# A change to a kernel

A Trainium2 kernel in raw Bass. Each change is traced through the code before it is run; then its result is given, and at the end why.

## The inputs

The reference program's inputs, by name, type and shape:

~~~text
x: float32 [8, 256, 128]
itok_B_0_2: int32 [8]
fside_Bx8_0: float32 [8, 8]
condB_sharedgateprob: float32 [8]
L0_cond_W1: float32 [128, 32]
L0_cond_b1: float32 [32]
L0_cond_v: float32 [32]
L0_ffn_ln1_g: float32 [128]
L0_ffn_ln1_b: float32 [128]
L0_ffn_w1: float32 [512, 128]
L0_ffn_b1: float32 [512]
L0_ffn_ln2_g: float32 [512]
L0_ffn_ln2_b: float32 [512]
L0_ffn_w2: float32 [128, 512]
L0_ffn_b2: float32 [128]
L1_cond_Wg: float32 [8, 128, 512]
L1_cond_Wu: float32 [8, 128, 512]
L1_cond_Wd: float32 [8, 512, 128]
L1_cond_Sg: float32 [128, 512]
L1_cond_Su: float32 [128, 512]
L1_cond_Sd: float32 [512, 128]
L1_ffn_w_gate: int32 [384, 128]
L1_ffn_w_up: int32 [384, 128]
L1_ffn_w_down: int32 [128, 384]
~~~

## The kernel

This version passes the check below. Parts that the changes do not touch are left out, as marked.

~~~python
from contextlib import ExitStack
import concourse.bass as bass
from concourse import mybir
F32 = mybir.dt.float32
F32R = mybir.dt.float32r
BF16 = mybir.dt.bfloat16
I32 = mybir.dt.int32
ALU = mybir.AluOpType
ACT = mybir.ActivationFunctionType
AX_X = mybir.AxisListType.X
P = 128
NEG = -1e30
LO = 32
# ... lines 14 to 16 left out
ROUND = 12582912.0
# ... lines 18 to 44 left out
LAG = 5
LAST_LAG = 3
# ... lines 47 to 61 stand in the diff
    eng.wait_ge(sem, value)
def build(nc, x, itok, fside, sgate, c_w1, c_b1, c_v, ln1_g, ln1_b, w1, b1, ln2_g, ln2_b, w2, b2,
          Wg, Wu, Wd, Sg, Su, Sd, w_gate, w_up, w_down, out):
    B, S, D = x.shape
    A = c_w1.shape[1]
    H = w1.shape[0]
    E, _, F = Wg.shape
    H1 = w_gate.shape[0]
    NX = E + 1
    NB = 2
    TT = NB * S
    NBLK = TT // P
    LB = S // P
    NT = B * S // TT
    FC = F // P
    HC = H // P
    GC = H1 // P
# ... lines 79 to 101 left out
        earlier = [q for q in FIRST_OF if BANK[q] == BANK[k] and FIRST_OF[q] < FIRST_OF[k]]
        return max(earlier, key=FIRST_OF.get) if earlier else None
# ... lines 104 to 124 left out
    with ExitStack() as ctx:
        def sb(name, shape, dt=F32):
            return ctx.enter_context(nc.sbuf_tensor(name, shape, dt))
        def psum(name, shape, dt=F32):
            return ctx.enter_context(nc.psum_tensor(name, shape, dt))
        def sem(name):
            return ctx.enter_context(nc.semaphore(name))
        gate_ps = psum("gate_ps", [P, 2, TT])
        up_ps = psum("up_ps", [P, 2, TT])
        down_ps = psum("down_ps", [P, 2, TT])
        bank_a = psum("bank_a", [P, 512])
        bank_b = psum("bank_b", [P, 512])
# ... lines 137 to 140 left out
        w1q = sb("w1q", [P, H], BF16)
        w2q = sb("w2q", [P, HC, D], BF16)
        cw1 = sb("cw1", [P, A])
# ... lines 144 to 151 left out
        b1_bc = sb("b1_bc", [P, H])
        g2_bc = sb("g2_bc", [P, H])
        be2_bc = sb("be2_bc", [P, H])
        b2_bc = sb("b2_bc", [P, D])
# ... lines 156 to 159 left out
        ident = sb("ident", [P, P])
# ... lines 161 to 163 left out
        neg_ident = sb("neg_ident", [P, P], F32R)
        ones = sb("ones", [P, P])
        half = sb("half", [P, NBLK])
        magic = sb("magic", [P, 2])
        cnt_base = sb("cnt_base", [P, 3, LB])
        itok_f = sb("itok_f", [P, B])
        kind_all = sb("kind_all", [P, 3, B])
        cnt_all = sb("cnt_all", [P, B, LB])
        cnt_tmp = sb("cnt_tmp", [P, B, LB])
# ... lines 173 to 176 left out
        wscale = sb("wscale", [P, 2])
# ... lines 178 to 185 left out
        itok_r = sb("itok_r", [NB, 1], I32)
# ... lines 187 to 194 left out
        a1 = sb("a1", [P, NBLK])
        lnx = sb("lnx", [P, NBLK, D])
# ... lines 197 to 202 stand in the diff
        mrow = hid[0:NB, 0, 0:S]
        cmax = hid[0:NB, 0, S:2 * S]
        pT = hid[:, 2:4, :].rearrange("p b (l j) -> p b l j", l=LB)
# ... lines 206 to 213 left out
        q1T = q2[:, 1, :]
# ... lines 215 to 217 left out
        xT_hi = sb("xT_hi", [P, TT], F32R)
        xT_lo = sb("xT_lo", [P, TT], F32R)
        w12 = x1_all[:, NBLK:3 * NBLK, :].rearrange("p (n c) d -> p n (c d)", n=2)
        silu = sb("silu", [P, 3, TT])
        wf_raw = silu[:, :, 0:H1]
# ... lines 223 to 234 stand in the diff
        kinds_in = sem("kinds_in")
        ln1_in = sem("ln1_in")
        w12_in = sem("w12_in")
        wf_in = sem("wf_in")
        first_in = sem("first_in")
# ... lines 240 to 245 stand in the diff
        wqT_ok = sem("wqT_ok")
        wqT_read = sem("wqT_read")
# ... lines 248 to 255 left out
        itok_in = sem("itok_in")
# ... lines 257 to 272 left out
        neg_ok = sem("neg_ok")
# ... lines 274 to 285 left out
        am1_step = sem("am1_step")
        q1_ok = sem("q1_ok")
# ... lines 288 to 293 stand in the diff
        bns2_ok = sem("bns2_ok")
        mv2_ok = sem("mv2_ok")
# ... lines 296 to 340 left out
        def ffn0_bank(t, j):
            return (bank_a, bank_a, gate_ps[:, 1, :], down_ps[:, 0, :])[j] if t == 0 else bank_a
        def turn_bank(t, j):
            return down_ps[:, 1, :] if t == 0 and j % 2 else bank_b[:, :]
        def x1T_bank(t, j=0):
            return up_ps[:, 0 if j == NBLK - 1 else 1, :] if t == 0 else bank_b[:, :]
        def half_cols(h):
# ... lines 348 to 353 stand in the diff
        def last_turn_bank(i):
            return (bank_a[:, 0:S], gate_ps[:, (CHUNKS - 2) % 2, 0:S])[i]
        block = ctx.enter_context(nc.Block())
        def expert_dma(eng, e, part):
            st = stage[:, e % 2, part * F:(part + 1) * F]
            src = ((Wg, Wu, Wd)[part][e] if e < E else (Sg, Su, Sd)[part])
            if part == 2:
                st, src = st.rearrange("p (c d) -> p c d", c=FC), src.rearrange("(c p) d -> p c d", p=P)
            eng.dma_start(st, src).then_inc(raw_in[e % 2][part], 16)
# ... lines 363 to 366 left out
        def _(sp):
            def store_rows(rows, done):
                sp.wait_ge(out_ok, done)
                sp.dma_start(out_tiles[:, rows, :], x1_all[:, rows, :]).then_inc(stored, 16)
            def store_tile(t):
                store_rows(slice(t * NBLK, (t + 1) * NBLK), t + 1)
            def load_tile(t):
                sp.wait_ge(x1_ok, NBLK * t)
                sp.wait_ge(bar_ok, t)
                sp.dma_start(xin[:, :, 0:D], x_tiles[:, t * NBLK:(t + 1) * NBLK, :]).then_inc(x_in, 16)
                sp.dma_start(itok_r[:, :], itok[t * NB:(t + 1) * NB].rearrange("(b o) -> b o", o=1))\
                    .then_inc(itok_in, 16)
# ... lines 379 to 388 stand in the diff
            for n, wsrc in enumerate((w_gate, w_up)):
                sp.dma_start(wf_raw[:, n, :].bitcast(I32).rearrange("p (c d) -> p c d", c=GC),
                             wsrc.rearrange("(c p) d -> p c d", p=P)).then_inc(wf_in, 16)
# ... lines 392 to 399 stand in the diff
                sp.dma_start(dst[:, :], src.partition_broadcast(P)).then_inc(small_in, 16)
            for e in range(2, NX):
                for part in range(3):
                    expert_split(sp, e - 2, part + 1)
                    expert_dma(sp, e, part)
                if e == EXPERTS_BEFORE + 1:
# ... lines 406 to 412 left out
            sp.wait_ge(stored, 16 * (NT + 1))
# ... lines 414 to 416 left out
        def _(pool):
            pool.memset(half[:, :], -0.5).then_inc(const_ok, 1)
            pool.memset(magic[:, 0:1], ROUND)
            pool.memset(magic[:, 1:2], -ROUND)
            pool.memset(ident[:, :], 0.0).then_inc(const_ok, 1)
            pool.memset(ident_bf[:, :], 0.0).then_inc(const_ok, 1)
            pool.memset(neg_f32, 0.0).then_inc(const_ok, 1)
            pool.memset(ones[:, :], 1.0).then_inc(const_ok, 1)
            pool.memset(xin[:, :, D:D + 1], 1.0).then_inc(const_ok, 1)
            pool.wait_ge(const_ok, 6)
            for m in (ident, ident_bf):
                pool.affine_select(out=m[:, :], in_=m[:, :], compare_op=ALU.not_equal, fill=1.0, base=0,
                                   pattern=[[-1, P]], channel_multiplier=1).then_inc(const_ok, 1)
# ... lines 430 to 450 left out
            def layer0(slot, t):
                if slot == 1:
                    at_least(pool, itok_in, 16 * t + 16)
                    at_least(pool, mrow_ok, t)
                    pool.tensor_copy(kind_r[:, 2:3], itok_r[:, :]).then_inc(bar_step, 1)
# ... lines 456 to 466 left out
                    pool.tensor_scalar(bar_r[:, 2:3], kind_r[:, 3:4], NEG, None, ALU.mult).then_inc(bar_ok, 1)
# ... lines 468 to 474 left out
                if slot == 11:
                    pool.wait_ge(v1_step, 2 * t + 2)
                    at_least(pool, ln1_ok, t)
                    pool.tensor_tensor(a1[:, :], v1[:, 1, :], half[:, :], ALU.pow).then_inc(a1_ok, 1)
                if slot == (14 if t == 0 else XB_SLOT):
                    at_least(pool, pool_ok, NB * t + NB)
                    pool.tensor_tensor(xb, xb, b2_bc[:, :].unsqueeze(1).to_broadcast([P, NBLK, D]), ALU.add)\
# ... lines 482 to 488 stand in the diff
                    at_least(pool, ln2_ok, NBLK * t)
                    for i in range(2):
                        pair = slice(2 * i, 2 * i + 2)
                        pool.wait_ge(v2_ok, 2 * t + i + 1)
                        pool.tensor_tensor(a2[:, pair], v2[:, pair], half[:, pair], ALU.pow).then_inc(a2_ok, 1)
# ... lines 494 to 499 stand in the diff
            def low(g):
                pool.wait_ge(hi_ok, g + 1)
                pool.tensor_tensor(h_lo[:, g % RING, :], prod[:, g % 3, :], h_hi[:, g % RING, :].bitcast(F32),
                                   ALU.subtract).then_inc(lo_pool_ok, 1)
            def tile(t, ahead):
                for pos in range(len(SEQ[t])):
# ... lines 506 to 508 left out
                    if ahead is not None:
                        for slot in slots_at(t, pos):
# ... lines 511 to 519 stand in the diff
            for g in range(BASE[NT] - 1, CHUNKS):
                if not by_dve(g):
                    low(g)
        @block.scalar
        def _(act):
            def split_high(e, part):
# ... lines 526 to 531 stand in the diff
                    .then_inc(wlo_ok, 1)
            def layer0(slot, t):
                if slot == 1:
# ... lines 535 to 539 left out
                    else:
                        act.wait_ge(xaT_ok, t + 2)
                        act.activation(xT[:, :], bank_a[:, :], ACT.Copy).then_inc(xT_ok, 1)
                if slot == 3:
                    act.wait_ge(attn_ok, t + 1)
                    act.activation(tanhT, bank_b[:, 0:P], ACT.Tanh, bias=bv_all[:, 0:1]).then_inc(tanh_ok, 1)
                if slot == 4 and t == 0:
                    act.wait_ge(prefix_ok, 1)
                    act.wait_ge(bar_ok, 1)
                    act.activation(mrow, pmax[:, 1:S + 1], ACT.Identity, bias=bar_r[:, 0:1]).then_inc(barred_ok, 1)
                    act.wait_ge(scol_ps, 1)
                    act.activation(scol[:, :], bank_a[:, 0:NBLK], ACT.Copy).then_inc(scol_ok, 1)
                if slot == 8:
                    act.wait_ge(scol_ok, t + 1)
                    for b in range(NB):
                        bank = (bank_a, bank_b)[b]
                        act.wait_ge(diff_ok, NB * t + b + 1)
                        for l in range(LB):
                            ins = act.activation(pT[:, b, l, :], bank[:, l * S:(l + 1) * S], ACT.Exp,
                                                 bias=scol[:, b * LB + l:b * LB + l + 1])
                        ins.then_inc(p_ok, 1)
                if slot in Q1_SLOT and not (t == 0 and slot == Q1_SLOT[1]):
                    half_rows = range(NBLK // 2) if t > 0 and slot == Q1_SLOT[0] else range(NBLK // 2, NBLK)
                    act.wait_ge(am1_step, 3 * t + 3)
                    for j in half_rows:
                        ins = act.activation(lnx[:, j, :], lnx[:, j, :], ACT.Identity, bias=magic[:, 0:1],
                                             scale=am1[:, 2, j:j + 1])
                    ins.then_inc(q1f_ok, 1)
                if slot == Q1_SLOT[1] and t > 0:
                    act.wait_ge(q1f_ok, 2 * t + 1)
                    at_least(act, q2ps_ok, NBLK * t)
                    act.activation(q1[:, :, :], lnx[:, :, :], ACT.Identity, bias=magic[:, 1:2]).then_inc(q1_ok, 1)
# ... lines 572 to 587 stand in the diff
                        act.activation(hid[:, j, :], hid[:, j, :], ACT.Identity, bias=magic[:, 0:1],
                                       scale=am2[:, 2, j:j + 1]).then_inc(q2f_ok, 1)
                        if t > 0:
                            act.wait_ge(q2f_ok, NBLK * t + j + 1)
                            at_least(act, q2ps_ok, NBLK * (t - 1) + j + 1)
# ... lines 593 to 602 left out
                if slot == 37 and t == 0:
                    act.wait_ge(x1T_first_ps, 1)
                    act.activation(xT_hi[:, first_cols], x1T_bank(0)[:, first_cols], ACT.Copy).then_inc(xhi_first_ok, 1)
                if slot == END:
# ... lines 607 to 609 left out
                    act.activation(xT_hi[:, cols], x1T_bank(t, NBLK - 1)[:, cols], ACT.Copy).then_inc(xhi_ok, 1)
            def high(g):
                act.wait_ge(prod_ok, g + 1)
                at_least(act, down_ok, g - RING + 1)
                act.activation(h_hi[:, g % RING, :], prod[:, g % 3, :], ACT.Copy).then_inc(hi_ok, 1)
# ... lines 615 to 636 left out
            def tile(t, ahead):
                for pos in range(len(SEQ[t])):
# ... lines 639 to 651 left out
                    if t == 0 and pos in SPLIT_FIRST:
                        split_high(*SPLIT_FIRST[pos])
                if ahead is not None:
# ... lines 655 to 676 stand in the diff
                    split_high(n // 3, n % 3)
                if slot == 22:
                    act.wait_ge(wfT_ok, 3)
                    for n in range(3):
                        ins = act.activation(wf[:, n, :], ffn1_ps[n], ACT.Copy)
# ... lines 682 to 695 left out
        def _(dve):
            def kinds():
                dve.wait_ge(kinds_in, 16)
                dve.tensor_copy(itok_f[:, :], itok_bc[:, :]).then_inc(scal_ok, 2)
                dve.wait_ge(scal_ok, 2)
                for k in range(2):
                    dve.tensor_scalar(kind_all[:, k, :], itok_f[:, :], float(k), None, ALU.is_equal)\
                        .then_inc(scal_ok, 1)
                dve.wait_ge(scal_ok, 4)
                dve.tensor_scalar(kind_all[:, 2, :], kind_all[:, 0, :], -1.0, 1.0, ALU.mult, ALU.add)\
                    .then_inc(scal_ok, 1)
                dve.wait_ge(scal_ok, 5)
# ... lines 708 to 713 stand in the diff
                    .then_inc(wide_ok, 1)
                dve.tensor_copy(repeat[:, :].rearrange("p (j a) -> p j a", j=NBLK),
                                ident[0:A, 0:A].unsqueeze(1).to_broadcast([A, NBLK, A])).then_inc(wide_ok, 1)
                dve.wait_ge(cw_in, 16)
                dve.wait_ge(wide_ok, 3)
                dve.tensor_copy(cw1_wide[:, :].rearrange("p (j c) -> p j c", j=NBLK)[:, :, 0:A],
                                cw1[:, :].unsqueeze(1).to_broadcast([P, NBLK, A])).then_inc(wide_ok, 1)
            def repeated_small():
                dve.wait_ge(bv_ps, 1)
                dve.tensor_copy(bv_all[:, :], down_ps[:, 0, 0:2]).then_inc(wide_ok, 1)
                dve.wait_ge(wide_ok, 5)
                dve.tensor_scalar(v_all[:, :, :].rearrange("p b l -> p (b l)"), own_block[:, :], bv_all[:, 1:2], None,
                                  ALU.mult).then_inc(wide_ok, 1)
            def first_kind_id():
                dve.wait_ge(const_ok, 9)
                dve.wait_ge(scal_ok, 6)
                for b in range(NB):
                    for k in range(3):
# ... lines 732 to 760 stand in the diff
                    .then_inc(wsum_ok, 1)
            def quantise_weights():
                dve.wait_ge(wsum_ok, 3)
                dve.tensor_scalar(wdeq[:, :], down_ps[:, 1, 0:2], 1.0 / (H * D), CLIP_EPS, ALU.mult, ALU.max)\
                    .then_inc(wmean_ok, 1)
                dve.wait_ge(wmean_ok, 1)
                dve.reciprocal(wscale[:, :], wdeq[:, :]).then_inc(wmean_ok, 1)
                dve.wait_ge(wmean_ok, 2)
                raw = w12
                for n in range(2):
                    dve.tensor_scalar(raw[:, n, :], raw[:, n, :], wscale[:, n:n + 1], 1.0, ALU.mult, ALU.min)\
                        .then_inc(wmean_ok, 1)
# ... lines 773 to 783 stand in the diff
                    dve.wait_ge(fills_ok, 3)
                    srow = bank_b[0:NB, 0:S]
# ... lines 786 to 789 left out
                if slot == 5:
                    dve.wait_ge(bar_ok, t + 1)
                    dve.wait_ge(prefix_ok, t + 1)
                    if t > 0:
                        dve.wait_ge(scol_ps, t + 1)
                        dve.tensor_copy(scol[:, :], bank_a[:, 0:NBLK]).then_inc(scol_ok, 1)
                        dve.wait_ge(diff_ok, NB * t)
                        dve.tensor_scalar(mrow, pmax[:, 1:S + 1], bar_r[:, 0:1], None, ALU.add).then_inc(barred_ok, 1)
                    dve.wait_ge(scan_ok, t + 1)
                    dve.tensor_tensor(cmax, pmax[:, 0:S], smax[:, 2:S + 2], ALU.max).then_inc(max_step, 1)
                if slot == 6:
                    dve.wait_ge(barred_ok, t + 1)
                    dve.scalar_tensor_tensor(out=mrow, in0=smax[:, 1:S + 1], scalar=bar_r[:, 1:2],
                                             in1=mrow, op0=ALU.add, op1=ALU.max).then_inc(max_step, 1)
                    dve.wait_ge(max_step, 2 * t + 2)
                    dve.wait_ge(neg_ok, 3)
# ... lines 806 to 812 left out
                pooled = [(bank_a, bank_b)[j // LB][:, (j % LB) * (D + 1):(j % LB + 1) * (D + 1)]
                          for j in range(NBLK)]
                if slot == 10:
                    for b in range(NB):
                        dve.wait_ge(pool_ok, NB * t + b + 1)
# ... lines 818 to 824 stand in the diff
                            (bank_a, bank_b)[b][:, 0:LB * (D + 1)].rearrange("p (j c) -> p j c", j=LB)[:, :, D:D + 1],
                            cnt_all[:, t * NB + b, :].unsqueeze(2), ALU.mult)
                    ins.then_inc(den_step, 1)
                    dve.wait_ge(den_step, t + 1)
                    dve.scalar_tensor_tensor(out=v1[:, 0, :], in0=den[:, :], scalar=LN_EPS, in1=den[:, :],
                                             op0=ALU.mult, op1=ALU.mult).then_inc(v1_step, 1)
                if slot == 11:
# ... lines 832 to 838 left out
                    dve.tensor_tensor(v1[:, 1, :], mv[:, :, 1], v1[:, 0, :], ALU.add).then_inc(v1_step, 1)
# ... lines 840 to 853 left out
                if slot == 13:
# ... lines 855 to 859 left out
                    dve.tensor_scalar(am1[:, 1, :], am1[:, 0, :], CLIP_EPS, 1.0 / QMAX, ALU.max, ALU.mult)\
                        .then_inc(am1_step, 1)
                    dve.wait_ge(am1_step, 3 * t + 2)
# ... lines 863 to 878 stand in the diff
                    if slot == GELU_SLOT:
                        pair = range(2 * i, 2 * i + 2)
                        for j in pair:
                            dve.wait_ge(gelu_ok, NBLK * t + j + 1)
                            ins = dve.bn_stats(stats2[:, j, :], hid[:, j, :])
# ... lines 884 to 898 left out
                for j in range(NBLK):
                    if slot == (FIRST_NORM if t == 0 else NORM_SLOT)[j]:
# ... lines 901 to 903 left out
                        dve.scalar_tensor_tensor(out=hid[:, j, :], in0=hid[:, j, :], scalar=a2[:, j:j + 1],
                                                 in1=be2_bc[:, :], op0=ALU.mult, op1=ALU.add).then_inc(ln2_ok, 1)
# ... lines 906 to 969 left out
            def output(t):
                dve.wait_ge(fps_ok, t + 1)
                dve.wait_ge(x1kept, t + 1)
                rows = x1_all[:, t * NBLK:(t + 1) * NBLK, :]
                dve.tensor_tensor(rows, bank_b[:, :].rearrange("p (j d) -> p j d", j=NBLK), rows, ALU.add)\
                    .then_inc(out_ok, 1)
            def last_output():
                dve.wait_ge(x1kept, NT)
                for i in range(2):
                    dve.wait_ge(fps_ok, NT + i)
                    rows = x1_all[:, last_rows(i), :]
# ... lines 981 to 1009 left out
            for slot in range(END + 1):
                if slot == 0:
# ... lines 1012 to 1014 left out
                    kinds()
                    repeated_small()
# ... lines 1017 to 1030 stand in the diff
                tile(t, t + 1 if t + 1 < NT else None)
            low(BASE[NT] - 1)
            multiply(BASE[NT])
# ... lines 1034 to 1041 left out
        def _(pe):
            def repeat_small():
                pe.wait_ge(first_in, 16 * 2)
                pe.wait_ge(wide_ok, 3)
                pe.matmul(down_ps[:, 0, 0:2], repeat[:, :], bv[:, :], start=True, stop=True).then_inc(bv_ps, 1)
            def mean_weights():
                pe.wait_ge(wsum_ok, 2)
                pe.matmul(down_ps[:, 1, 0:2], ones[:, :], absum[:, :], start=True, stop=True).then_inc(wsum_ok, 1)
            def transpose_ffn0():
                pe.wait_ge(wq_ok, 2)
                for n in range(2):
                    for c in range(HC):
                        ins = pe.transpose(down_ps[:, n, c * P:(c + 1) * P], w12[:, n, c * P:(c + 1) * P], ident[:, :])
# ... lines 1055 to 1060 stand in the diff
                                           ident[:, :])
                    ins.then_inc(wfT_ok, 1)
# ... lines 1063 to 1070 left out
            def layer0(slot, t):
# ... lines 1072 to 1106 left out
                if slot == 8:
                    pe.wait_ge(mrow_lo_ok, t + 1)
                    for b in range(NB):
                        blocks = (bank_a, bank_b)[b][:, :].rearrange("p (l j) -> p l j", l=LB)
                        rows = mrow_two[:, :].unsqueeze(1).to_broadcast([LO + NB, LB, S])
                        pe.matmul(blocks, neg_sel[:, b, :], rows, start=False, stop=True, skip_group_check=True)\
                            .then_inc(diff_ok, 1)
                if slot == 9:
                    for b in range(NB):
                        pe.wait_ge(p_ok, NB * t + b + 1)
                        for j in range(LB):
                            dst = (bank_a, bank_b)[b][:, j * (D + 1):(j + 1) * (D + 1)]
# ... lines 1119 to 1122 left out
                if slot == 17:
                    if t == 0:
                        for j in range(NBLK):
                            h = j // LB
                            pe.wait_ge(q1f_ok if h else q1f_dve_ok, 1)
# ... lines 1128 to 1133 stand in the diff
                            ins = pe.transpose(bank_a[:, 0:TT // 2].bitcast(BF16)[:, j * P:(j + 1) * P], q1[:, j, :],
                                               ident_bf[:, :])
# ... lines 1136 to 1146 stand in the diff
                            pe.wait_ge(q2f_ok, j + 1)
# ... lines 1148 to 1154 stand in the diff
                            if j >= 2:
                                pe.wait_ge(q2T_ok, j - 1)
                            bank, rows, unit = turn_bank(t, j), hid, ident
                        else:
                            if j >= 1:
                                pe.wait_ge(q2T_ok, NBLK * t + j)
                            bank, rows, unit = turn_bank(t, j)[:, 0:TT // 2].bitcast(BF16), q2, ident_bf
# ... lines 1162 to 1164 left out
                for j in range(NBLK):
                    if slot == (FIRST_FFN0 if t == 0 else FFN0_SLOT)[j]:
                        pe.wait_ge(q2T_ok, NBLK * t + j + 1)
                        if t == 0 and j >= 2:
                            pe.wait_ge(wlo_ok, 3 * EXPERTS_BEFORE - 1)
# ... lines 1170 to 1174 left out
                for j in blocks:
                    pe.wait_ge(x1_ok, NBLK * t + j + 1)
                    ins = pe.transpose(x1T_bank(t, j)[:, j * P:(j + 1) * P], x1[:, j, :], ident[:, :])
                    if j == NBLK - 1:
# ... lines 1179 to 1184 stand in the diff
                if w_lo is not None:
                    ins = pe.matmul(dst, w_lo, m_hi, start=False, stop=last)
# ... lines 1187 to 1215 left out
            def down(g):
# ... lines 1217 to 1228 left out
                if kind == "expert":
# ... lines 1230 to 1234 left out
                    first, last = f == 0, f == FC - 1
                else:
                    w = wf[:, 2, c * P:(c + 1) * P], None
                    first, last = c == 0, c == GC - 1
                halves(down_ps[:, BANK[k], :], *w, h_hi[:, n, :], h_lo[:, n, :], first, last).then_inc(down_ok, 1)
# ... lines 1240 to 1246 stand in the diff
            def last_turn_back():
                for i in range(2):
# ... lines 1249 to 1273 left out
            pe.wait_ge(const_ok, 5)
# ... lines 1275 to 1333 left out
~~~

## The check

Each version is built for the chip and then run in the instruction-level simulator with its race detector on. The run must end, and the outputs must be finite and agree with the reference within bounds. A version can fail by a data race, a semaphore race, a deadlock, NaN or inf, wrong values, a read of memory that it has not written, or a refusal by the build. The simulator fills memory that was never written with NaN and refuses most reads of bytes that still belong to an earlier tile.

## Change 1, to the kernel above

~~~diff
--- before.py
+++ after.py
@@ -47,15 +47,17 @@
 END_LAG = 2
 IDLE_END = 2
 RING = 6
-EXPERTS_BEFORE = 4
-HIGH_PRE = {3: (0,), 4: (1, 2, 3), 8: (4, 5), 9: (6,), 17: (7, 8), 22: (9, 10), 24: (11,)}
-LOW_PE = {3: (0,), 9: (1, 2, 3, 4), 20: (5, 6, 7, 8), 24: (9, 10, 11)}
-LOW_TAKE = {8: (0,), 9: (1,), 10: (2, 3), 17: (4,), 22: (5, 6), 24: (7, 8), 25: (9, 10), 26: (11,)}
+EXPERTS_BEFORE = 3
+HIGH_PRE = {3: (0,), 4: (1, 2, 3), 8: (4, 5), 9: (6,), 17: (7,), 22: (8,)}
+LOW_PE = {3: (0,), 9: (1, 2, 3, 4), 20: (5, 6, 7, 8)}
+LOW_TAKE = {8: (0,), 9: (1,), 10: (2, 3), 17: (4,), 22: (5, 6), 24: (7, 8)}
 IDLE_FIRST = 5
-IDLE_AFTER = {0: 1, 2: 2, 7: 1, 8: 3}
-IDLE_IN_BANK_OF = {26: (2, 9), 27: (2, 9), 28: (2, 9), 29: (1, 9), 38: (1, 10)}
-SPLIT_FIRST = {3: (4, 0), 4: (4, 1), 7: (4, 2), 9: (5, 0), 12: (5, 1), 13: (5, 2), 15: (6, 0), 16: (6, 1), 17: (6, 2),
-               18: (7, 0), 19: (7, 1), 20: (7, 2), 23: (8, 0), 26: (8, 1), 28: (8, 2)}
+IDLE_AFTER = {2: 2, 7: 1, 8: 3}
+IDLE_IN_BANK_OF = {26: (2, 6), 27: (2, 6), 28: (2, 6), 29: (1, 6), 38: (1, 7)}
+SPLIT_FIRST = {0: (3, 0), 1: (3, 1), 2: (3, 2), 3: (4, 0), 4: (4, 1), 7: (4, 2), 9: (5, 0), 12: (5, 1), 13: (5, 2), 15: (6, 0),
+               16: (6, 1), 17: (6, 2), 18: (7, 0), 19: (7, 1), 20: (7, 2), 23: (8, 0), 26: (8, 1), 28: (8, 2)}
+FLOATS_BEHIND = 8
+DVE_TAKES = 1
 def at_least(eng, sem, value):
     if isinstance(value, int) and value <= 0:
         return
@@ -197,6 +199,8 @@
         x1 = lnx
         am1 = sb("am1", [P, 3, NBLK])
         rs1 = sb("rs1", [P, NBLK])
+        inv_hi = sb("inv_hi", [P, NBLK], F32R)
+        inv_wide = sb("inv_wide", [P, NBLK, 2 * LO + 1])
         hid = sb("hid", [P, NBLK, H])
         xT = hid[:, 0, :]
         tanhT = hid[:, 1, 0:P]
@@ -223,12 +227,15 @@
         prod = silu
         h_hi = sb("h_hi", [P, RING, TT], F32R)
         h_lo = sb("h_lo", [P, RING, TT], F32R)
+        b1_rows = h_lo[0:2 * LO + 1, 0, :]
+        inv_rows = h_lo[0:2 * LO + 1, 1, :]
         acc = sb("acc", [P, TT])
         neg_f32 = acc[0:LO + NB, 0:NB * P].rearrange("p (b q) -> p b q", b=NB)
         fT = sb("fT", [P, TT])
         y_hi = sb("y_hi", [P, TT], F32R)
         y_lo = sb("y_lo", [P, TT], F32R)
         small_in = sem("small_in")
+        b1_in = sem("b1_in")
         cw_in = sem("cw_in")
         wide_ok = sem("wide_ok")
         bv_ps = sem("bv_ps")
@@ -240,6 +247,7 @@
         raw_in = [[sem(f"raw_in{n}_{part}") for part in range(3)] for n in range(2)]
         const_ok = sem("const_ok")
         scal_ok = sem("scal_ok")
+        cnt_ok = sem("cnt_ok")
         wsum_ok = sem("wsum_ok")
         wmean_ok = sem("wmean_ok")
         wq_ok = sem("wq_ok")
@@ -288,6 +296,12 @@
         rs1_ok = sem("rs1_ok")
         q1ps_ok = sem("q1ps_ok")
         q1T_ok = sem("q1T_ok")
+        q1T_act_ok = sem("q1T_act_ok")
+        b1_hi_ok = sem("b1_hi_ok")
+        b1_ok = sem("b1_ok")
+        inv_step = sem("inv_step")
+        inv_ps = sem("inv_ps")
+        inv_ok = sem("inv_ok")
         z_ps = sem("z_ps")
         z_ok = sem("z_ok")
         gelu_ok = sem("gelu_ok")
@@ -348,6 +362,10 @@
             return slice(h * S, (h + 1) * S)
         xaT_bank = (bank_a[:, :], up_ps[:, 0, :])
         q1_bank = (bank_a[:, :], up_ps[:, 1, :])
+        def z_bank(t, j):
+            first = (bank_b[:, :], down_ps[:, 1, :], bank_a[:, :], down_ps[:, 0, :])
+            return first[j] if t == 0 else (bank_b, bank_a)[j % 2][:, :]
+        inv_bank = down_ps[0:2 * LO + 1, 0, :]
         first_cols, last_cols = slice(0, (NBLK - 1) * P), slice((NBLK - 1) * P, TT)
         def last_rows(i):
             return slice((NT - 1) * NBLK + i * LB, (NT - 1) * NBLK + (i + 1) * LB)
@@ -379,10 +397,10 @@
             for h, arrived in enumerate((x_first_in, x_in)):
                 sp.dma_start(xin[:, h * LB:(h + 1) * LB, 0:D], x_tiles[:, h * LB:(h + 1) * LB, :]).then_inc(arrived, 16)
             sp.dma_start(itok_bc[:, :], itok.partition_broadcast(P)).then_inc(kinds_in, 16)
-            sp.dma_start(itok_r[:, :], itok[0:NB].rearrange("(b o) -> b o", o=1)).then_inc(itok_in, 16)
             sp.dma_start(w12[:, 0, :].rearrange("p (c d) -> p c d", c=HC),
                          w1.rearrange("(c p) d -> p c d", p=P)).then_inc(w12_in, 16)
             sp.dma_start(w12[:, 1, :], w2).then_inc(w12_in, 16)
+            sp.dma_start(itok_r[:, :], itok[0:NB].rearrange("(b o) -> b o", o=1)).then_inc(itok_in, 16)
             for e in range(2):
                 for part in range(3):
                     expert_dma(sp, e, part)
@@ -392,8 +410,8 @@
             sp.dma_start(wf_raw[:, 2, :].bitcast(I32), w_down).then_inc(wf_in, 16)
             for dst, src in ((g1_bc, ln1_g), (be1_bc, ln1_b)):
                 sp.dma_start(dst[:, :], src.partition_broadcast(P)).then_inc(ln1_in, 16)
-            for dst, src in ((b1_bc, b1), (b2_bc, b2)):
-                sp.dma_start(dst[:, :], src.partition_broadcast(P)).then_inc(small_in, 16)
+            sp.dma_start(b1_bc[:, :], b1.partition_broadcast(P)).then_inc(b1_in, 16)
+            sp.dma_start(b2_bc[:, :], b2.partition_broadcast(P)).then_inc(small_in, 16)
             sp.dma_start(fs_bc[:, :, :], fside.partition_broadcast(P)).then_inc(small_in, 16)
             sp.dma_start(sg_bc[:, :], sgate.partition_broadcast(P)).then_inc(small_in, 16)
             for dst, src in ((g2_bc, ln2_g), (be2_bc, ln2_b)):
@@ -482,7 +500,9 @@
                         .then_inc(xb_ok, 1)
                 if slot == 13:
                     at_least(pool, am1_step, 3 * t + 3)
-                    at_least(pool, z_ok, NBLK * t)
+                    at_least(pool, z_ok, NBLK * (t - 1))
+                    if t == 1:
+                        pool.wait_ge(gelu_ok, NBLK)
                     at_least(pool, wmean_ok, 2)
                     pool.tensor_scalar(rs1[:, :], am1[:, 1, :], wdeq[:, 0:1], None, ALU.mult).then_inc(rs1_ok, 1)
                 if slot == 22:
@@ -494,6 +514,18 @@
                 if slot == 38:
                     at_least(pool, x1_ok, NBLK * t + NBLK)
                     pool.tensor_copy(x1_all[:, t * NBLK:(t + 1) * NBLK, :], x1[:, :, :]).then_inc(x1kept, 1)
+            def counts():
+                pool.wait_ge(scal_ok, 6)
+                pool.tensor_tensor(cnt_all[:, :, :], kind_all[:, 0, :].unsqueeze(2).to_broadcast([P, B, LB]),
+                                   cnt_base[:, 0, :].unsqueeze(1).to_broadcast([P, B, LB]), ALU.mult).then_inc(cnt_ok, 1)
+                for k in (1, 2):
+                    pool.wait_ge(cnt_ok, 2 * k - 1)
+                    pool.tensor_tensor(cnt_tmp[:, :, :], kind_all[:, k, :].unsqueeze(2).to_broadcast([P, B, LB]),
+                                       cnt_base[:, k, :].unsqueeze(1).to_broadcast([P, B, LB]), ALU.mult)\
+                        .then_inc(cnt_ok, 1)
+                    pool.wait_ge(cnt_ok, 2 * k)
+                    pool.tensor_tensor(cnt_all[:, :, :], cnt_all[:, :, :], cnt_tmp[:, :, :], ALU.add)\
+                        .then_inc(cnt_ok, 1)
             def ffn1_floats():
                 pool.wait_ge(wf_in, 48)
                 pool.tensor_copy(wf_raw, wf_raw.bitcast(I32)).then_inc(wfloat_ok, 1)
@@ -511,9 +543,11 @@
                             layer0(slot, ahead)
             for slot in range(END):
                 if slot == 14:
-                    pool.wait_ge(small_in, 16 * 6)
+                    pool.wait_ge(small_in, 16 * 5)
                 layer0(slot, 0)
-                if slot == 8:
+                if slot == 1:
+                    counts()
+                if slot == FLOATS_BEHIND:
                     ffn1_floats()
             for t in range(NT):
                 tile(t, t + 1 if t + 1 < NT else None)
@@ -526,6 +560,14 @@
                 cols = slice(part * F, (part + 1) * F)
                 act.wait_ge(raw_in[e % 2][part], raw_count(e))
                 act.activation(wx_hi[:, e, cols], stage[:, e % 2, cols], ACT.Copy).then_inc(whi_ok, 1)
+            def transposed_quantised():
+                act.wait_ge(wqT_ok, 2)
+                for n, dst in enumerate((w1q[:, :], w2q[:, :, :].rearrange("p c d -> p (c d)"))):
+                    ins = act.activation(dst, down_ps[:, n, :], ACT.Identity, bias=magic[:, 1:2])
+                ins.then_inc(wqT_read, 2)
+            def bias_rows():
+                act.wait_ge(b1_in, 16)
+                act.activation(b1_rows[:, :], b1_bc[0:2 * LO + 1, :], ACT.Copy).then_inc(b1_hi_ok, 1)
             def low_take(n):
                 act.wait_ge(wlo_ps, n + 1)
                 act.activation(wx_lo[:, n // 3, (n % 3) * F:(n % 3 + 1) * F], low_bank(n), ACT.Copy)\
@@ -572,16 +614,26 @@
                 if slot == 17:
                     if t == 0:
                         for h in range(2):
-                            act.wait_ge(q1ps_ok, h + 1)
-                            act.activation(q1T[:, half_cols(h)], q1_bank[h][:, half_cols(h)], ACT.Identity,
-                                           bias=magic[:, 1:2]).then_inc(q1T_ok, 1)
+                            act.wait_ge(inv_ps, h + 1)
+                            act.activation(inv_rows[:, half_cols(h)], inv_bank[:, half_cols(h)], ACT.Copy)\
+                                .then_inc(inv_ok, 1)
+                            if h >= DVE_TAKES:
+                                act.wait_ge(q1ps_ok, h + 1)
+                                act.activation(q1T[:, half_cols(h)], q1_bank[h][:, half_cols(h)], ACT.Identity,
+                                               bias=magic[:, 1:2]).then_inc(q1T_act_ok, 1)
                     else:
                         act.wait_ge(q1ps_ok, t + 2)
-                        act.activation(q1T, bank_a[:, 0:TT // 2].bitcast(BF16), ACT.Copy).then_inc(q1T_ok, 1)
+                        act.activation(q1T, bank_a[:, 0:TT // 2].bitcast(BF16), ACT.Copy).then_inc(q1T_act_ok, 1)
                 if slot == GELU_SLOT:
                     for j in range(NBLK):
-                        act.wait_ge(z_ok, NBLK * t + j + 1)
-                        act.activation(hid[:, j, :], hid[:, j, :], ACT.Gelu).then_inc(gelu_ok, 1)
+                        if t == 0:
+                            act.wait_ge(z_ps, j + 1)
+                            act.wait_ge(rs1_ok, 1)
+                            act.activation(hid[:, j, :], z_bank(0, j), ACT.Gelu, scale=rs1[:, j:j + 1])\
+                                .then_inc(gelu_ok, 1)
+                        else:
+                            act.wait_ge(z_ok, NBLK * (t - 1) + j + 1)
+                            act.activation(hid[:, j, :], hid[:, j, :], ACT.Gelu).then_inc(gelu_ok, 1)
                 for j in range(NBLK):
                     if slot == (FIRST_ROUND if t == 0 else ROUND_SLOT)[j]:
                         act.wait_ge(am2_step, 13 * t + 3 * j + 3)
@@ -655,22 +707,27 @@
                     layer0(END, ahead)
                 if t < NT - 1:
                     high(BASE[t + 1] - 1)
-            act.dma_start(cw1[:, :], c_w1).then_inc(cw_in, 16)
             act.dma_start(bv[:, 0:1], c_b1.rearrange("(a o) -> a o", o=1)).then_inc(first_in, 16)
             act.dma_start(bv[:, 1:2], c_v.rearrange("(a o) -> a o", o=1)).then_inc(first_in, 16)
+            act.dma_start(cw1[:, :], c_w1).then_inc(cw_in, 16)
             act.wait_ge(const_ok, 1)
             act.activation(warm[:, :], half[:, 0:1], ACT.Exp)
             act.wait_ge(const_ok, 9)
             act.activation(neg_sel[:, :, :], neg_f32, ACT.Copy).then_inc(neg_ok, 1)
             act.activation(mrow_two[:, :].rearrange("p (b q) -> p b q", b=NB), neg_f32, ACT.Copy,
                            scale=0.0).then_inc(neg_ok, 1)
-            act.activation(neg_ident[:, :], ident[:, :], ACT.Copy, scale=-1.0).then_inc(neg_ok, 1)
             for slot in range(END + 1):
                 if slot == 3:
                     act.wait_ge(wide_ok, 5)
                 layer0(slot, 0)
+                if slot == 1:
+                    act.activation(neg_ident[:, :], ident[:, :], ACT.Copy, scale=-1.0).then_inc(neg_ok, 1)
                 if slot == 8:
                     act.activation(warm[:, :], half[:, 0:1], ACT.Gelu)
+                if slot == 9:
+                    transposed_quantised()
+                if slot == 10:
+                    bias_rows()
                 for n in LOW_TAKE.get(slot, ()):
                     low_take(n)
                 for n in HIGH_PRE.get(slot, ()):
@@ -708,6 +765,7 @@
                 dve.tensor_tensor(kind_all[:, 2, :], kind_all[:, 2, :], kind_all[:, 1, :], ALU.subtract)\
                     .then_inc(scal_ok, 1)
             def wide_weights():
+                dve.memset(inv_wide[:, :, :], 0.0).then_inc(inv_step, 1)
                 dve.memset(cw1_wide[:, :], 0.0).then_inc(wide_ok, 1)
                 dve.wait_ge(const_ok, 8)
                 dve.tensor_reduce(own_block[:, :], ident[:, :].rearrange("p (j a) -> p j a", j=NBLK), AX_X, ALU.add)\
@@ -732,29 +790,15 @@
                         ins = dve.tensor_scalar(kind_id[:, b, k, :], ident_bf[:, :], kind_all[:, k, b:b + 1], None,
                                                 ALU.mult)
                 ins.then_inc(kind_ok, 3)
-            def counts():
-                dve.wait_ge(const_ok, 13)
-                dve.wait_ge(scal_ok, 6)
-                dve.tensor_tensor(cnt_all[:, :, :], kind_all[:, 0, :].unsqueeze(2).to_broadcast([P, B, LB]),
-                                  cnt_base[:, 0, :].unsqueeze(1).to_broadcast([P, B, LB]), ALU.mult)\
-                    .then_inc(scal_ok, 1)
-                for k in (1, 2):
-                    dve.wait_ge(scal_ok, 5 + 2 * k)
-                    dve.tensor_tensor(cnt_tmp[:, :, :], kind_all[:, k, :].unsqueeze(2).to_broadcast([P, B, LB]),
-                                      cnt_base[:, k, :].unsqueeze(1).to_broadcast([P, B, LB]), ALU.mult)\
-                        .then_inc(scal_ok, 1)
-                    dve.wait_ge(scal_ok, 6 + 2 * k)
-                    dve.tensor_tensor(cnt_all[:, :, :], cnt_all[:, :, :], cnt_tmp[:, :, :], ALU.add)\
-                        .then_inc(scal_ok, 1)
             def mixture_scalars():
-                dve.wait_ge(small_in, 16 * 6)
+                dve.wait_ge(small_in, 16 * 5)
                 dve.tensor_scalar(one_m_sg[:, :], sg_bc[:, :], -1.0, 1.0, ALU.mult, ALU.add).then_inc(scal_ok, 1)
                 dve.tensor_copy(coef_all[:, :, E], sg_bc[:, :]).then_inc(scal_ok, 1)
-                dve.wait_ge(scal_ok, 13)
+                dve.wait_ge(scal_ok, 8)
                 dve.tensor_tensor(coef_all[:, :, 0:E], fs_bc[:, :, :],
                                   one_m_sg[:, :].unsqueeze(2).to_broadcast([P, B, E]), ALU.mult)\
                     .then_inc(scal_ok, 1)
-                dve.wait_ge(scal_ok, 14)
+                dve.wait_ge(scal_ok, 9)
             def sum_weights(n):
                 dve.wait_ge(w12_in, 32)
                 dve.tensor_reduce(absum[:, n:n + 1], w12[:, n, :], AX_X, ALU.add, apply_absolute_value=True)\
@@ -773,11 +817,6 @@
                 for n in range(2):
                     dve.wait_ge(wmean_ok, 3 + n)
                     dve.tensor_scalar(raw[:, n, :], raw[:, n, :], -1.0, ROUND, ALU.max, ALU.add).then_inc(wq_ok, 1)
-            def transposed_quantised():
-                dve.wait_ge(wqT_ok, 2)
-                for n, dst in enumerate((w1q[:, :], w2q[:, :, :].rearrange("p c d -> p (c d)"))):
-                    ins = dve.tensor_scalar(dst, down_ps[:, n, :], ROUND, None, ALU.subtract)
-                ins.then_inc(wqT_read, 2)
             def layer0(slot, t):
                 if slot == 4:
                     dve.wait_ge(srow_ps, t + 1)
@@ -818,7 +857,7 @@
                         for j in range(b * LB, (b + 1) * LB):
                             ins = dve.bn_stats(stats[:, j, :], pooled[j][:, 0:D])
                     ins.then_inc(bns_ok, 1)
-                    dve.wait_ge(scal_ok, 11)
+                    dve.wait_ge(cnt_ok, 5)
                     for b in range(NB):
                         ins = dve.tensor_tensor(
                             den[:, b * LB:(b + 1) * LB].unsqueeze(2),
@@ -863,16 +902,30 @@
                     dve.reciprocal(am1[:, 2, :], am1[:, 1, :]).then_inc(am1_step, 1)
                     if t == 0:
                         dve.wait_ge(am1_step, 3)
+                        dve.wait_ge(wmean_ok, 2)
+                        dve.wait_ge(inv_step, 1)
+                        dve.tensor_scalar(inv_hi[:, :], am1[:, 2, :], wscale[:, 0:1], None, ALU.mult).then_inc(inv_step, 1)
                         for j in range(NBLK // 2):
                             ins = dve.tensor_scalar(lnx[:, j, :], lnx[:, j, :], am1[:, 2, j:j + 1], ROUND, ALU.mult,
                                                     ALU.add)
                         ins.then_inc(q1f_dve_ok, 1)
+                        dve.wait_ge(inv_step, 2)
+                        dve.tensor_copy(inv_wide[:, :, 0:1], inv_hi[:, :].bitcast(F32).unsqueeze(2))
+                        dve.tensor_copy(inv_wide[:, :, 2 * LO:2 * LO + 1], inv_hi[:, :].bitcast(F32).unsqueeze(2))
+                        dve.scalar_tensor_tensor(out=inv_wide[:, :, LO], in0=am1[:, 2, :], scalar=wscale[:, 0:1],
+                                                 in1=inv_hi[:, :].bitcast(F32), op0=ALU.mult, op1=ALU.subtract)\
+                            .then_inc(inv_step, 1)
+                if slot == 17 and t == 0:
+                    for h in range(DVE_TAKES):
+                        dve.wait_ge(q1ps_ok, h + 1)
+                        dve.tensor_scalar(q1T[:, half_cols(h)], q1_bank[h][:, half_cols(h)], ROUND, None, ALU.subtract)\
+                            .then_inc(q1T_ok, 1)
                 for j in range(NBLK):
-                    if slot == (18, 19, 20, 21)[j]:
+                    if t > 0 and slot == (18, 19, 20, 21)[j]:
                         dve.wait_ge(z_ps, NBLK * t + j + 1)
                         if j == 0:
                             dve.wait_ge(rs1_ok, t + 1)
-                        dve.scalar_tensor_tensor(out=hid[:, j, :], in0=(bank_b, bank_a)[j % 2][:, :],
+                        dve.scalar_tensor_tensor(out=hid[:, j, :], in0=z_bank(t, j),
                                                  scalar=rs1[:, j:j + 1], in1=b1_bc[:, :], op0=ALU.mult,
                                                  op1=ALU.add).then_inc(z_ok, 1)
                 for i in range(2):
@@ -1017,14 +1070,15 @@
                     first_kind_id()
                     sum_weights(0)
                 if slot == 18:
-                    dve.wait_ge(small_in, 16 * 6)
+                    dve.wait_ge(small_in, 16 * 5)
                 layer0(slot, 0)
                 if slot == 6:
                     sum_weights(1)
-                    counts()
                     quantise_weights()
-                if slot == 13:
-                    transposed_quantised()
+                if slot == 12:
+                    dve.wait_ge(b1_hi_ok, 1)
+                    dve.tensor_tensor(b1_rows[LO:LO + 1, :], b1_bc[LO:LO + 1, :], b1_rows[LO:LO + 1, :].bitcast(F32),
+                                      ALU.subtract).then_inc(b1_ok, 1)
                 if slot == END:
                     mixture_scalars()
             for t in range(NT):
@@ -1055,6 +1109,7 @@
                     ins.then_inc(wqT_ok, 1)
             def transpose_ffn1():
                 pe.wait_ge(wfloat_ok, 1)
+                pe.wait_ge(gelu_ok, NBLK)
                 for n in range(3):
                     for c in range(GC):
                         ins = pe.transpose(ffn1_ps[n][:, c * P:(c + 1) * P], wf_raw[:, n, c * P:(c + 1) * P],
@@ -1128,6 +1183,7 @@
                             ins = pe.transpose(q1_bank[h][:, j * P:(j + 1) * P], lnx[:, j, :], ident[:, :])
                             if j == LB - 1:
                                 ins.then_inc(q1ps_ok, 1)
+                                inverse_scales()
                     else:
                         pe.wait_ge(q1_ok, t)
                         for j in range(NBLK):
@@ -1136,11 +1192,24 @@
                     ins.then_inc(q1ps_ok, 1)
                 for j in range(NBLK):
                     if slot == (18, 18, 19, 20)[j]:
-                        pe.wait_ge(q1T_ok, j // LB + 1 if t == 0 else t + 2)
-                        if j >= 2:
-                            pe.wait_ge(z_ok, NBLK * t + j - 1)
-                        pe.matmul((bank_b, bank_a)[j % 2][:, :], q1T[:, j * P:(j + 1) * P], w1q[:, :],
-                                  start=True, stop=True).then_inc(z_ps, 1)
+                        rows = q1T[:, j * P:(j + 1) * P]
+                        if t == 0:
+                            if j // LB < DVE_TAKES:
+                                pe.wait_ge(q1T_ok, j // LB + 1)
+                            else:
+                                pe.wait_ge(q1T_act_ok, j // LB + 1 - DVE_TAKES)
+                            if j == NBLK - 1:
+                                pe.wait_ge(inv_ok, 2)
+                            pe.matmul(z_bank(0, j), rows, w1q[:, :], start=True, stop=False)
+                            pe.wait_ge(inv_ok, j // LB + 1)
+                            pe.wait_ge(b1_ok, 1)
+                            pe.matmul(z_bank(0, j), inv_rows[:, j * P:(j + 1) * P], b1_rows[:, :], start=False,
+                                      stop=True).then_inc(z_ps, 1)
+                        else:
+                            pe.wait_ge(q1T_act_ok, t + 2 - DVE_TAKES)
+                            if j >= 2:
+                                pe.wait_ge(z_ok, NBLK * (t - 1) + j - 1)
+                            pe.matmul(z_bank(t, j), rows, w1q[:, :], start=True, stop=True).then_inc(z_ps, 1)
                 for j in range(NBLK):
                     if slot == (FIRST_TURN if t == 0 else TURN_SLOT)[j]:
                         if t == 0:
@@ -1148,7 +1217,10 @@
                         else:
                             pe.wait_ge(q2_ok, NBLK * (t - 1) + j + 1)
                         if j == 0:
-                            pe.wait_ge(z_ok, NBLK * t + NBLK)
+                            if t == 0:
+                                pe.wait_ge(gelu_ok, NBLK)
+                            else:
+                                pe.wait_ge(z_ok, NBLK * t)
                             at_least(pe, out_ok, t - 1)
                         if t == 0:
                             pe.wait_ge(wf_ok, 1)
@@ -1179,6 +1251,13 @@
                         ins.then_inc(x1T_ps, 1)
                     if t == 0 and j == NBLK - 2:
                         ins.then_inc(x1T_first_ps, 1)
+            def inverse_scales():
+                pe.wait_ge(inv_step, 3)
+                pe.wait_ge(wqT_read, 2)
+                for j in range(NBLK):
+                    ins = pe.transpose(inv_bank[:, j * P:(j + 1) * P], inv_wide[:, j, :], ident[:, :])
+                    if j % LB == LB - 1:
+                        ins.then_inc(inv_ps, 1)
             def halves(dst, w_hi, w_lo, m_hi, m_lo, first, last):
                 pe.matmul(dst, w_hi, m_hi, start=first, stop=False)
                 ins = pe.matmul(dst, w_hi, m_lo, start=False, stop=last and w_lo is None)
@@ -1240,7 +1319,7 @@
             def turn_back(t):
                 pe.wait_ge(fT_ok, t + 1)
                 if t < NT - 2:
-                    pe.wait_ge(z_ok, NBLK * (t + 2) + NBLK - 1)
+                    pe.wait_ge(z_ok, NBLK * (t + 1) + NBLK - 1)
                 for j in range(NBLK):
                     ins = pe.transpose(bank_b[:, j * P:(j + 1) * P], ffn_out()[:, j * P:(j + 1) * P], ident[:, :])
                 ins.then_inc(fps_ok, 1)
~~~

### Trace

1. Inventory, in the diff's order.
- Constants: `EXPERTS_BEFORE` 4 to 3; the `HIGH_PRE`, `LOW_PE`, `LOW_TAKE`, `IDLE_*` and `SPLIT_FIRST` tables; new `FLOATS_BEHIND`, `DVE_TAKES`.
- Buffers: new `inv_hi`, `inv_wide`. `b1_rows` and `inv_rows` are views of `h_lo` ring slots 0 and 1, rows 0..64.
- Semaphores: new `b1_in`, `cnt_ok`, `q1T_act_ok`, `b1_hi_ok`, `b1_ok`, `inv_step`, `inv_ps`, `inv_ok`.
- Banks: `z_bank` spreads tile 0 over bank_b, down 1, bank_a, down 0. `inv_bank` is down 0.
- SP: `itok_r` load moved; `b1` leaves `small_in`.
- Pool: z/gelu wait in slot 13; `counts` moves here; `small_in` 5.
- ACT: takes `transposed_quantised`, `bias_rows`, `inv_rows`, half of q1T, and a direct Gelu from PSUM; DMA order and `neg_ident` moved.
- DVE: memset and fill of `inv_wide`, half of q1T, z only for t > 0, low part of b1, new `scal_ok` numbers.
- PE: `inverse_scales`, a second z matmul at t = 0, new gelu/z waits.

2. Expert tables. With 3 experts the low pieces are 0..8. `LOW_PE` lists 0; 1-4; 5-8. `LOW_TAKE` lists 0; 1; 2,3; 4; 5,6; 7,8. `HIGH_PRE` lists 0..8. `SPLIT_FIRST` now begins at (3,0), so highs run on from 9 without a gap. The PE wait `3 * EXPERTS_BEFORE - 1` is 8, met by takes 0..7 in slot 24. These counts close; `low_bank` and the PE low code are left out.

3. `small_in`. Increments are now b2, fs, sg, g2, be2: five, 80 in total. All three printed waits use `16 * 5`. b1 is awaited by `b1_in` 16 in `bias_rows`; later DVE reads of `b1_bc` at t = 1 follow DVE's own `b1_hi_ok` wait, which follows that load.

4. `scal_ok` and `cnt_ok`. `kinds` gives 2 + 2 + 1 + 1 = 6. Mixture adds two, to 8, then 9, as awaited. Pool `counts`: the first product gives 1; k=1 waits 1 and 2 and ends at 3; k=2 waits 3 and 4 and ends at 5. DVE waits 5. The dropped `const_ok` 13 wait concerned `cnt_base`, whose writer stands in left-out lines. Whether `counts` is ordered after that writer cannot be settled further.

5. Could ACT or DVE block on the moved weight read? ACT slot 9 waits `wqT_ok` 2, from PE after `wq_ok` 2, from DVE slot 6. DVE slot 12 waits `b1_hi_ok`, from ACT slot 10. DVE slot 6 precedes DVE slot 12, so DVE has released PE by then. The slot at which PE calls `transpose_ffn0` is left out; no printed line forms a cycle. The values are right: Identity with bias `magic[:, 1:2]` = -ROUND replaces the subtraction.

6. `neg_ok`. Two increments come before the loop and the third after slot 1. DVE slot 6 waits for 3, and ACT slot 1 needs nothing from DVE slot 6 at t = 0 in printed lines. `ident` is covered by `const_ok` 9.

7. Banks at t = 0. `inverse_scales` waits `wqT_read` 2, so ACT has left both down banks. It writes four [65, 128] transposes into down 0 and increments `inv_ps` at j = 1 and 3. It is called once, inside `if j == LB - 1` with LB = 2. ACT reads the halves after `inv_ps` 1 and 2. Half 0 is read (columns 0..255) while PE may still write blocks 2 and 3 in the same bank: could this be a collision? `inv_ps` 1 rises after block 1, and PE goes straight on to block 2 in down 0, quadrants 0..2. ACT reads the same bank and quadrants once `inv_ps` reaches 1. The Trainium skill's PSUM page says any two engines on one bank × quadrant at once raise an error, disjoint columns included. Whether this simulator reports a conflict for disjoint bytes is not shown. Comparable code: tile 0's q1 halves use two separate banks, so they do not settle it. This stays a possible fault of kind B, dependent on what the detector models.

8. z banks. j=0 uses bank_b and j=1 down 1, after `q1T_ok` 1. j=2 uses bank_a, whose q1 half 0 DVE has read before `q1T_ok` 1. j=3 uses down 0 after `inv_ok` 2. The second matmul waits `inv_ok` j//2+1 and `b1_ok` 1. ACT's Gelu waits `z_ps` j+1 and `rs1_ok`. Tile 1's z needs `q1T_act_ok` 1+2-1 = 2: one from t=0 half 1, one from t=1. `z_ok` now counts from tile 1: Gelu 4(t-1)+j+1, PE 4(t-1)+j-1, `turn_back` 4(t+1)+3 for tile t+2. All agree.

9. Initialisation of `inv_wide`. `inv_step` goes 1 (memset), 2 (`inv_hi`), 3 (last fill). Columns 0, 32 and 64 are filled, the others are zero, and PE waits 3. DVE fills run in the engine's FIFO. All 65 rows of `inv_rows` come from written PSUM. `b1_rows` is written by ACT in rows 0..64. The zero rows multiply finite copies of b1. No NaN here.

10. The arithmetic of the bias product. The Gelu input is rs1·(q·w + extra), with rs1 = am1[1]·wdeq, so `extra` must be b1/rs1 = b1·inv, where inv = am1[2]·wscale. With hi/lo splits the three wanted terms are inv_hi·b_hi, inv_lo·b_hi and inv_hi·b_lo. Rows of `inv_wide` after transposing:
 - column 0: `inv_wide[:, :, 0:1]` gets inv_hi;
 - column 32: `out=inv_wide[:, :, LO]` gets inv·1 - inv_hi = inv_lo;
 - column 64: `2 * LO:2 * LO + 1` gets inv_hi.
 Rows of `b1_rows`: `bias_rows` sets all 65 to b_hi. DVE slot 12 then rewrites `b1_rows[LO:LO + 1, :]` only, row 32, as b1 - b_hi = b_lo.

11. Does another line lower row 64? The only printed writers of `b1_rows` are those two, and h_lo slot 0 is otherwise written by expert work later. Sum over rows: row 0 gives inv_hi·b_hi; row 32 gives inv_lo·b_lo; row 64 gives inv_hi·b_hi. The total is about 2·inv·b1. With b1 = 0.1 and rs1 = 0.01, inv = 100 and `extra` is 20 instead of 10; after scaling, z carries 0.2 where 0.1 belongs. The cross terms are also lost, but the doubling is what matters.

12. Reach of this. All four blocks of tile 0 use it, tiles t > 0 add `b1_bc` once on DVE. So tile 0 has bias 2·b1 before Gelu, LayerNorm 2 and quantisation, and its outputs move. A b1 of zeros would hide it, and the input data is not shown; a bias split into three rows for precision suggests nonzero data.

13. Legality. DVE's row-32 instruction has both inputs and its output on partition 32. F32R operands meet F32R in the second z matmul, and bf16 meets bf16 in the first. `z_bank` is one 2 KiB bank. `inv_wide` adds 4·65·4 = 1040 bytes per partition, and `inv_hi` 16; the limit sum cannot be formed.

14. Weighing. Counts, banks and waits close on printed lines except the half-bank read of step 7, which is only possible. The doubled bias of steps 10 and 11 is met on every schedule and gives finite numbers. The forecast is wrong values in tile 0, with a PSUM conflict as the lesser alternative.

Verdict before the run: it gives wrong values (chance of passing: 7 in 100).

### Result

The version failed with a data race.

~~~text
PsumBankConflict: PSUM bank conflict (core 0): Activation READ(down_ps) and the earlier PE WRITE(down_ps) both use PSUM bank 4, partitions 0-31, and nothing orders them: the earlier instruction is PE instruction #70 and engine Activation is only synchronized with PE instructions through #68.
Prior Instruction I-3344 :  PE Matmult out=[dt.float32@down_ps_set+384:[[1024, 65], [1, 128]]] in=[dt.float32@ident_set:[[128, 128], [1, 128]], dt.float32@inv_wide_set+195:[[260, 128], [1, 65]]] start_tensor_calc=True stop_tensor_calc=True is_transpose=True tile_size=(128, 128) tile_position=(0, 0)  update:S[inv_ps]++1
Current Instruction I-621 : ACT Activation wait:S[inv_ps]>=1 out=[dt.float32r@h_lo_set+512:[[3072, 65], [1, 256]]] in=[dt.float32@down_ps_set:[[1024, 65], [1, 256]], 0, 1, 0] func=ActivationFunctionType.Copy  update:S[inv_ok]++1
~~~

## Trying a fix

Step 7 foresaw this: Activation's `down_ps` half read waits `inv_ps` 1, synchronized through PE #68, while PE #70 writes columns 384 onward of bank 4. Both reads must wait for 2. Steps 10 and 11's doubled bias also needs b_lo in row 64, paired with inv_hi.

~~~diff
--- before.py
+++ after.py
@@ -615,5 +615,5 @@
                     if t == 0:
                         for h in range(2):
-                            act.wait_ge(inv_ps, h + 1)
+                            act.wait_ge(inv_ps, 2)
                             act.activation(inv_rows[:, half_cols(h)], inv_bank[:, half_cols(h)], ACT.Copy)\
                                 .then_inc(inv_ok, 1)
@@ -1078,5 +1078,6 @@
                 if slot == 12:
                     dve.wait_ge(b1_hi_ok, 1)
-                    dve.tensor_tensor(b1_rows[LO:LO + 1, :], b1_bc[LO:LO + 1, :], b1_rows[LO:LO + 1, :].bitcast(F32),
+                    dve.tensor_tensor(b1_rows[2 * LO:2 * LO + 1, :], b1_bc[2 * LO:2 * LO + 1, :],
+                                      b1_rows[2 * LO:2 * LO + 1, :].bitcast(F32),
                                       ALU.subtract).then_inc(b1_ok, 1)
                 if slot == END:
~~~

Waiting for `inv_ps` 2 puts all four transposes before either read, and PE needs nothing from ACT between them, so no cycle arises. The z matmul into the same bank already waits `inv_ok` 2. Row 64 now gives inv_hi·b_lo and row 32 inv_lo·b_hi, which ends the doubling. No space or count changes. The remaining risk is a conflict that the first stop hid, likely around left-out users of the banks or `cnt_base`. Chance of passing: 71 in 100.

The patched version passed the check.

The run bears out the bank order: with `inv_ps` 2 awaited, no conflict is reported, and the outputs agree within bounds; the patched version was not run on a chip. This is a cure. It gives up copying half 0 while blocks 2 and 3 are written, an overlap that one bank does not allow; a second bank for `inv_bank` would be another place to mend. The row 64 hunk was not tested alone.

## Why change 1 failed

The rule that decides the case is on the Trainium skill's PSUM page: two engines must not access one bank and quadrant at once, whatever the columns. Before the change these lines did not exist, and the q1 halves of tile 0, released one at a time in the same slot, stood in separate banks.

By the same page, an actual overlap on a chip raises `PSUM_COLLISION` and mostly gives the reader wrong data. How often the two would overlap here was not measured.

The trace in hindsight. Step 7 found the exact pair and quoted the page's rule, then left it as "a possible fault of kind B, dependent on what the detector models". The message shows that the detector applies the rule. Step 7 also set aside a sign in the code: `q1_bank` gives tile 0's two halves separate banks.

Step 14 then ranked it as "only possible". The missing order is in the code: no wait stands between the first increment of `inv_ps` and block 2. An unordered pair is reported during the run, before outputs are compared, so it came ahead of any wrong values.

Steps 10 and 11 hold by arithmetic, but the failing run stopped before its outputs were compared. The patched version lowers row 64 instead of row 32, so its rows give inv_hi·b_hi, inv_lo·b_hi and inv_hi·b_lo. No run had the doubled bias with the bank order mended, so whether it alone would have failed the bounds is not shown.

To carry over. When a semaphore releases a reader after the first part of a PSUM bank is written, check whether the writer goes on into the same bank and quadrant before the reader is done. Different columns do not separate them, and such a conflict should be ranked ahead of a fault seen only in the final values.
